# A change to a kernel

A Trainium2 kernel in raw Bass. Each change is traced through the code before it is run; then its result is given, and at the end why.

## The inputs

From the reference program:

~~~python
kernel_name = 'mk_seq_preln_d1_jaxref_r4_332231'
_drawn_inputs = setup_inputs
def setup_inputs(seed: int=0):
    np.random.seed(seed)
    _w = jnp.asarray
    def _L0_attn_setup():
        import jax, jax.numpy as jnp
        import numpy as np
        B, S, QD = (2, 1024, 512)
        H, D = (32, 64)
        INNER = H * D
        key = jax.random.key(seed)
        ks = jax.random.split(key, 6)
        scale = 1.0 / np.sqrt(QD)
        return {'hidden_states': jax.random.normal(ks[0], (B, S, QD), dtype=jnp.float32), 'Wq': jax.random.normal(ks[1], (QD, INNER), dtype=jnp.float32) * scale, 'Wk': jax.random.normal(ks[2], (QD, INNER), dtype=jnp.float32) * scale, 'Wv': jax.random.normal(ks[3], (QD, INNER), dtype=jnp.float32) * scale, 'Wo': jax.random.normal(ks[4], (INNER, QD), dtype=jnp.float32) * (1.0 / np.sqrt(INNER)), 'bo': jax.random.normal(ks[5], (QD,), dtype=jnp.float32) * 0.01}
    _L0_attn_in = _L0_attn_setup()
    def _L0_ffn_setup():
        import jax, jax.numpy as jnp
        import numpy as np
        E, TOP_K, D, H = (8, 2, 512, 352)
        B, S = (2, 512)
        key = jax.random.key(seed)
        ks = jax.random.split(key, 8)
        x = jax.random.normal(ks[0], (B, S, D), dtype=jnp.float32)
        gate_w = jax.random.normal(ks[1], (E, D), dtype=jnp.float32) * (1.0 / np.sqrt(D))
        gate_b = jax.random.normal(ks[2], (E,), dtype=jnp.float32) * 0.01
        bias = jnp.zeros((E,), dtype=jnp.float32)
        w1 = jax.random.normal(ks[3], (E, H, D), dtype=jnp.float32) * (1.0 / np.sqrt(D))
        b1 = jax.random.normal(ks[4], (E, H), dtype=jnp.float32) * 0.01
        w2 = jax.random.normal(ks[5], (E, D, H), dtype=jnp.float32) * (1.0 / np.sqrt(H))
        b2 = jax.random.normal(ks[6], (E, D), dtype=jnp.float32) * 0.01
        return {'x': x, 'gate_w': gate_w, 'gate_b': gate_b, 'bias': bias, 'w1': w1, 'b1': b1, 'w2': w2, 'b2': b2}
    _L0_ffn_in = _L0_ffn_setup()
    _d = {'L0_attn_hidden_states': _L0_attn_in['hidden_states'], 'L0_attn_Wq': _L0_attn_in['Wq'], 'L0_attn_Wk': _L0_attn_in['Wk'], 'L0_attn_Wv': _L0_attn_in['Wv'], 'L0_attn_Wo': _L0_attn_in['Wo'], 'L0_attn_bo': _L0_attn_in['bo'], 'L0_ffn_gate_w': _L0_ffn_in['gate_w'], 'L0_ffn_gate_b': _L0_ffn_in['gate_b'], 'L0_ffn_bias': _L0_ffn_in['bias'], 'L0_ffn_w1': _L0_ffn_in['w1'], 'L0_ffn_b1': _L0_ffn_in['b1'], 'L0_ffn_w2': _L0_ffn_in['w2'], 'L0_ffn_b2': _L0_ffn_in['b2']}
    _x0 = _d['L0_attn_hidden_states']
    _d['L0_attn_hidden_states'] = jax.random.normal(jax.random.fold_in(jax.random.key(seed), 1), (1, 2048, 512), dtype=_x0.dtype)
    del _x0
    return _d
def setup_inputs(seed=0):
    import zlib
    import numpy as np
    out = dict(_drawn_inputs(seed))
    spreads = {'L0_ffn_bias': (0.0, 0.1)}
    factors = {'L0_ffn_b1': 8.0, 'L0_ffn_b2': 8.0}
    for name, (base, spread) in spreads.items():
        noise = np.random.default_rng([zlib.crc32(name.encode()), seed]).standard_normal(out[name].shape)
        drawn = base * np.exp(spread * noise) if base else spread * noise
        out[name] = jnp.asarray(drawn.astype(out[name].dtype))
    for name, factor in factors.items():
        out[name] = (out[name] * factor).astype(out[name].dtype)
    return out
~~~

## The kernel

This version passes the check below. Parts that the changes do not touch are left out, as marked.

~~~python
from contextlib import ExitStack
import concourse.bass as bass
from concourse import mybir
F32 = mybir.dt.float32
F32R = mybir.dt.float32r
BF16 = mybir.dt.bfloat16
F16 = mybir.dt.float16
I32 = mybir.dt.int32
U32 = mybir.dt.uint32
ALU = mybir.AluOpType
ACT = mybir.ActivationFunctionType
AX_X = mybir.AxisListType.X
ds = bass.ds
P = 128
T = 2048
D = 512
INNER = 2048
HD = 64
NT = T // P
FB = D // P
# ... lines 21 to 25 left out
E = 8
H = 352
EH = E * H
HB = 3
HR = H - 2 * P
W1T = EH // P
# ... lines 32 to 34 left out
KB = 1024
BASE = 16512
def block_kernel(nc, x, Wq, Wk, Wv, Wo, bo, gate_w, gate_b, gbias, w1, b1, w2, b2, out):
    xnT_dram = nc.dram_tensor("xnT_dram", (NT, P, D), F32, kind="Internal").ap()
    xn2_dram = nc.dram_tensor("xn2_dram", (T + P, D), F32, kind="Internal").ap()
    def sb(name, cols, at, dt=F32, parts=P):
        assert at + (2 if dt in (BF16, F16) else 4) * cols <= 229344 - BASE, name
        return nc.alloc_sbuf_tensor_at(name, [parts, cols], dt, offset=BASE + at)
# ... lines 43 to 69 left out
    WQ_HI, WQ_LO = (64, 104, 112, 96), (72, 80, 120, 88)
    wq_hi = [sb(f"wq_hi{c}", FB * CW, WQ_HI[c] * KB, F32R) for c in range(NC)]
    wq_lo = [sb(f"wq_lo{c}", FB * CW, WQ_LO[c] * KB, F32R) for c in range(NC)]
    qsT_hi = sb("qsT_hi", 2 * CW, 136 * KB, F32R)
    qsT_lo = sb("qsT_lo", 2 * CW, 140 * KB, F32R)
    q = sb("q", 2 * CW, 144 * KB)
    qs = sb("qs", 2 * CW, 148 * KB)
    xnT_in = sb("xnT_in", D, 168 * KB)
    x_in = sb("x_in", D, 170 * KB)
# ... lines 79 to 85 stand in the diff
    bd_hi = sb("bd_hi", P, M0 + 1024, F32R)
    bd_lo = sb("bd_lo", P, M0 + 2048, F32R)
    bo_b = sb("bo_b", D, M0 + 3072)
# ... lines 89 to 98 stand in the diff
    st6 = sb("st6", 6, M0 + 5856)
    mv = sb("mv", 2, M0 + 5888)
    rs = sb("rs", 5, M0 + 5920)
    nrm = sb("nrm", 3 * HC, M0 + 5952)
    top = sb("top", NT * E, M0 + 6048)
    topi = sb("topi", NT * E, M0 + 6560, U32)
    slot_token = sb("slot_token", TW, M0 + 7072, I32)
    slot_gate = sb("slot_gate", TW, M0 + 7232)
    tile_expert = sb("tile_expert", TW, M0 + 7392, I32)
    b1T = sb("b1T", HB * E, M0 + 7552)
    gidx = sb("gidx", 2, M0 + 7648, I32)
    sidx = sb("sidx", 2, M0 + 7680, I32)
    b2T = sb("b2T", FB * E, M0 + 7712)
    zero = sb("zero", D, 198 * KB)
    w1_hi = sb("w1_hi", FB * EH, 0, F32R)
# ... lines 114 to 120 stand in the diff
             184 * KB, 184 * KB + 5664]
    w2_in = [sb(f"w2_in{e}", FB * W2C, w2_at[e]) for e in range(E)]
    R0 = 88 * KB
    slot_val = sb("slot_val", 2 * NT * 3 * TW, R0, F32R)
    hot = sb("hot", 2 * NT * E, R0 + 15360)
    RH = 4
    row_hot = sb("row_hot", RH * P, M0 + 1024, F32R)
    slot_of = sb("slot_of", NT * E, M0 + 3072)
    prod = sb("prod", 2 * NT * E, M0 + 3584)
    mask = sb("mask", (NT + 1) * E, M0 + 4608, BF16)
# ... lines 131 to 142 left out
    before = sb("before", P, R2 + 864, BF16)
# ... lines 144 to 157 left out
    y = sb("y", 2 * D, M0 + 1024)
    with ExitStack() as ctx:
        def pb(name, n=1):
            return ctx.enter_context(nc.psum_tensor(name, [P, n * 512], F32))
        def sem(name):
            return ctx.enter_context(nc.semaphore(name))
        pA = pb("pA", 4)
        pK = pb("pK", 2)
# ... lines 166 to 172 stand in the diff
        s_wq = [sem(f"s_wq{i}") for i in range(NC)]
        xnT_stored = sem("xnT_stored")
        ident_ready = sem("ident_ready")
# ... lines 176 to 183 stand in the diff
        nsum_ready = sem("nsum_ready")
        nclip_ready = sem("nclip_ready")
        nrec_ready = sem("nrec_ready")
        score_sum = sem("score_sum")
        var_ready = sem("var_ready")
        sqrt_ready = sem("sqrt_ready")
        xn_ready = sem("xn_ready")
        xn_kept = sem("xn_kept")
# ... lines 192 to 221 left out
        qs_ready = sem("qs_ready")
        qsT_put = sem("qsT_put")
        qsT_hi_ready = sem("qsT_hi_ready")
        qsT_lo_ready = sem("qsT_lo_ready")
        o_put = sem("o_put")
        s_xin = sem("s_xin")
        xb_ready = sem("xb_ready")
        x2_ready = sem("x2_ready")
# ... lines 230 to 238 stand in the diff
        r_consts = sem("r_consts")
        top_done = sem("top_done")
        topi_done = sem("topi_done")
# ... lines 242 to 247 stand in the diff
        w_hi_ready = sem("w_hi_ready")
        w_lo_ready = sem("w_lo_ready")
        r_chain = sem("r_chain")
        gap_ready = sem("gap_ready")
        exp_ready = sem("exp_ready")
        mask_ready = sem("mask_ready")
        rank_put = sem("rank_put")
        vals_ready = sem("vals_ready")
# ... lines 256 to 275 left out
        w1_rows = w1.rearrange("e h d -> (e h) d")
        WSTEPS = W1T + E * HB
        def w_step(k, w1_to, w2_to):
            bank = pA[:, (k % 4) * 512:(k % 4 + 1) * 512]
            if k < W1T:
                return bank.rearrange("p (f n) -> p f n", f=FB), P, \
                    w1_to[:, :].rearrange("p (f n) -> p f n", f=FB)[:, :, k * P:(k + 1) * P]
            w = min(P, W2C - (k - W1T) % HB * P)
            return bank[0:w], w, w2_to[0:w, (k - W1T) * D:(k - W1T + 1) * D]
# ... lines 285 to 307 left out
            m(n + 2)
            pair(n + 3)
            project(3)
            put_qsT(2)
            kv(n + 3)
            put_q(3)
            m(n + 3)
        block = ctx.enter_context(nc.Block())
# ... lines 316 to 321 stand in the diff
        def _(sp):
            def load_wk(c):
                sp.dma_start(wk_in[:, :].rearrange("p (f n) -> p f n", f=FB),
                             Wk[:, c * CW:(c + 1) * CW].rearrange("(f p) n -> p f n", p=P)).then_inc(s_wk, 16)
            for g in range(4):
                for t in range(4 * g, 4 * g + 4):
# ... lines 328 to 336 stand in the diff
            for c in range(1, NC):
                sp.wait_ge(wk_hi_ready, c)
                sp.wait_ge(wk_lo_ready, c)
                load_wk(c)
            def load_wq(c):
                sp.dma_start(wk_in[:, :].rearrange("p (f n) -> p f n", f=FB),
                             Wq[:, c * CW:(c + 1) * CW].rearrange("(f p) n -> p f n", p=P)).then_inc(s_wq[c], 16)
            def load_pair(n, b):
# ... lines 345 to 357 left out
            with sp.Fori(1, NP // 2 - 2) as h:
# ... lines 359 to 366 left out
                    sp.wait_ge(wq_hi_ready, 2 * c)
                    sp.wait_ge(wq_lo_ready, 2 * c)
                    load_wq(c)
            sp.wait_ge(m_put, NP)
            sp.wait_ge(m_lo_ready, NP)
            sp.wait_ge(xnT_stored, 64)
            sp.dma_start(xnT_in[:, :], xnT_dram[2]).then_inc(s_xnTin, 16)
            sp.dma_start(x_in[:, :], x[0:P, :]).then_inc(s_xin, 16)
# ... lines 375 to 383 stand in the diff
                sp.wait_ge(xnT_hi_ready, t + (NC * NT + 2))
                sp.wait_ge(xnT_lo_ready, t + (NC * NT + 2))
                if not isinstance(t, int) or t + 2 < NT:
                    sp.dma_start(xnT_in[:, :], xnT_dram[ds(t + 2, 1)].rearrange("a p n -> (a p) n")).then_inc(s_xnTin, 16)
                sp.wait_ge(x2_ready, t)
                sp.dma_start(out[ds((t - 1) * P, P), :], x2[:, :]).then_inc(x2_stored, 16)
                sp.wait_ge(xb_ready, t + 1)
# ... lines 391 to 397 stand in the diff
            sp.dma_start(out[(NT - 2) * P:(NT - 1) * P, :], x2[:, :]).then_inc(x2_stored, 16)
# ... lines 399 to 406 stand in the diff
            sp.dma_start(xn2_dram[(NT - 1) * P:NT * P, :], xn2[:, :]).then_inc(xn2_stored, 16)
# ... lines 408 to 422 stand in the diff
            sp.wait_ge(x2_stored, 16 * NT)
            sp.wait_ge(dump_stored, 32)
        @block.gpsimd
        def _(pool):
            pool.memset(ident[:, :], 1.0).then_inc(pool_own, 1)
            pool.wait_ge(pool_own, 1)
            pool.affine_select(ident[:, :], ident[:, :], pattern=[[-1, P]], base=0, channel_multiplier=1,
                               compare_op=ALU.is_equal, fill=0.0).then_inc(ident_ready, 1)
            pool.memset(eps[:, :], EPS).then_inc(consts_ready, 1)
# ... lines 432 to 438 stand in the diff
            def link(ins):
                linked[0] += 1
                ins.then_inc(pool_link, 1)
                pool.wait_ge(pool_link, linked[0])
            def add_k(c, n, b):
                acc = kacc[:, ds(c * CW, CW)]
                pool.wait_ge(k_hi_ready, n + 1)
                if not (isinstance(n, int) and n == 0):
                    pool.wait_ge(kacc_done, n)
                pool.nop(nofuse=True)
                pool.tensor_tensor(acc, acc, f(k_hi[:, b * CW:(b + 1) * CW]), ALU.add).then_inc(pool_own, 1)
# ... lines 450 to 452 left out
                pool.tensor_tensor(acc, acc, f(k_lo[:, b * CW:(b + 1) * CW]), ALU.add).then_inc(kacc_done, 1)
# ... lines 454 to 461 left out
            with pool.Fori(1, NT // 2 - 2) as p:
# ... lines 463 to 465 left out
            with pool.Fori(NT // 2 - 2, NT // 2) as p:
                for b in range(2):
                    add_k(0, 2 * p + b, b)
            with pool.Fori(1, NC) as c:
                with pool.Fori(0, NT // 2) as p:
# ... lines 471 to 496 left out
            pool.wait_ge(s_xin, 16)
            pool.tensor_tensor(xb[:, :], x_in[:, :], bo_b[:, :], ALU.add).then_inc(xb_ready, 1)
            with pool.Fori(1, NT) as t:
                pool.wait_ge(s_xin, 16 * t + 16)
                pool.wait_ge(x2_ready, t)
                pool.tensor_tensor(xb[:, :], x_in[:, :], bo_b[:, :], ALU.add).then_inc(xb_ready, 1)
            pool.wait_ge(x2_ready, NT)
            pool.wait_ge(qs_ready, NC * NT)
# ... lines 505 to 515 stand in the diff
            pool.wait_ge(dump_stored, 32)
            def gather(i, b, first=False):
                if not first:
                    pool.wait_ge(gT_put, i - 1)
                pool.tensor_copy(gidx[:, b:b + 1], slot_token[:, ds(i, 1)]).then_inc(gidx_ready, 1)
                pool.wait_ge(gidx_ready, i + 1)
                pool.nop(nofuse=True)
                pool.indirect_dma_start(xg[:, b * D:(b + 1) * D], None, xn2_dram,
                                        bass.IndirectOffsetOnAxis(gidx[:, b:b + 1].bitcast(U32), 0)).then_inc(s_g[b], 16)
            def add_out(i, b, first=False):
                if not first:
# ... lines 527 to 531 left out
                pool.indirect_dma_start(out, bass.IndirectOffsetOnAxis(sidx[:, b:b + 1].bitcast(U32), 0),
                                        y[:, b * D:(b + 1) * D], None, compute_op=ALU.add).then_inc(s_add, 16)
# ... lines 534 to 538 left out
            with pool.Fori(1, NS // 2 - 1) as h:
# ... lines 540 to 546 left out
        def _(act):
            def split_wk(c):
                act.wait_ge(s_wk, 16 * c + 16)
                for b in range(FB):
                    i = nc.scalar.copy(wk_hi[:, (c * FB + b) * CW:(c * FB + b + 1) * CW],
# ... lines 552 to 556 left out
            def put_xnT(t):
                act.wait_ge(xnT_put, t + 1)
                nc.scalar.copy(xnT[:, ds(t * D, D)], pT[:, :]).then_inc(xnT_ready, 1)
            def split_xnT(n, t, b):
# ... lines 561 to 565 left out
                nc.scalar.copy(xnT_hi[:, b * D:(b + 1) * D], xnT[:, ds(t * D, D)]).then_inc(xnT_hi_ready, 1)
            def split_xn(n, t, b):
                if not (isinstance(n, int) and n < 2):
                    act.wait_ge(a_done, n - 1)
                nc.scalar.copy(xn_hi[:, b * D:(b + 1) * D], xn[:, ds(t * D, D)]).then_inc(xn_hi_ready, 1)
            def split_k(n, b):
                act.wait_ge(kproj_done, n + 1)
                if not (isinstance(n, int) and n < 2):
                    act.wait_ge(a_done, n - 1)
                    act.wait_ge(kacc_done, n - 1)
                nc.scalar.activation(k_hi[:, b * CW:(b + 1) * CW], pK[:, b * 512:(b + 1) * 512],
                                     ACT.Relu).then_inc(k_hi_ready, 1)
            def put_at(c):
                act.wait_ge(a_done, c * NT + NT)
                for b in range(2):
# ... lines 581 to 591 stand in the diff
                sqrt_var(t)
                if t >= 2:
                    put_xnT(t - 2)
                    split_xnT(t - 2, t - 2, t - 2)
            act.wait_ge(xn_kept, 1)
            split_xn(0, 0, 0)
            def chunk0_pair(p):
                for b in range(2):
# ... lines 600 to 614 left out
            with act.Fori(1, 6) as p:
# ... lines 616 to 621 left out
            def act_pair(n, j, b, jn=None):
                act.wait_ge(s_wv[b], jn)
                nc.scalar.copy(wv_hi[:, :], wv_in[:, b * D:(b + 1) * D])
                nc.scalar.copy(wo_hi[:, :], wo_in[:, b * D:(b + 1) * D])
                nc.scalar.copy(hl(at_hl)[:, :, 0:P], blocks(at)[:, :, j * P:(j + 1) * P])
                nc.scalar.copy(ks_hl[:, 0:P], kacc[:, ds(n * P, P)]).then_inc(c_hi_ready, 1)
            def act_kv(n):
                act.wait_ge(kv_put, n + 1)
                nc.scalar.copy(part[:, :].rearrange("p (a n) -> p a n", a=2), halves(pT)[:, :, P:2 * P]).then_inc(part_ready, 1)
                act.wait_ge(kv_ready, n + 1)
                for h in range(2):
                    s = slice(h * HD, (h + 1) * HD)
                    i = nc.scalar.copy(bd_hi[s, s], kvT[s, s])
                i.then_inc(kv_hi_ready, 1)
            def act_m(n):
                act.wait_ge(m_put, n + 1)
                nc.scalar.copy(m_hi[:, ds(n * D, D)], m_bank(n)).then_inc(m_hi_ready, 1)
# ... lines 639 to 642 left out
            def act_steps(c, j, last):
                for i in range(4):
                    n = c * NT + 4 * j + i
                    split_k(n, i % 2)
                    split_xnT(n + 2, (i - 2 if last and i >= 2 else 4 * j + (i + 2)), i % 2)
                    if not (isinstance(n, int) and n == NC * NT - 1):
                        split_xn(n + 1, (0 if last and i == 3 else 4 * j + (i + 1)), 1 - i % 2)
# ... lines 650 to 662 left out
            def half_wq(c, h):
                act.wait_ge(s_wq[c], 16)
                s = slice(h * 2 * CW, (h + 1) * 2 * CW)
                nc.scalar.copy(wq_hi[c][:, s], wk_in[:, s]).then_inc(wq_hi_ready, 1)
            with act.Fori(1, NC - 1) as c:
# ... lines 668 to 676 left out
            def act_q(m, c, first):
                act.wait_ge(q_put, m + 1)
                if not (first and c < 2):
                    act.wait_ge(qs_ready, m - 1)
                nc.scalar.activation(q[:, (c % 2) * CW:(c % 2 + 1) * CW], pK[:, (c % 2) * 512:(c % 2 + 1) * 512],
                                     ACT.Relu).then_inc(q_ready, 1)
            def act_qsT(m, b):
                act.wait_ge(qsT_put, m + 1)
                if not (isinstance(m, int) and m < 2):
                    act.wait_ge(o_put, m - 1)
                nc.scalar.copy(qsT_hi[:, b * CW:(b + 1) * CW], pA[:, (2 + b) * 512:(3 + b) * 512]).then_inc(qsT_hi_ready, 1)
            def act_qx(t, b):
# ... lines 689 to 697 stand in the diff
                act_qsT(c, c % 2)
            def wq_chunk(c):
                for h in range(2):
                    half_wq(c, h)
            start_q(lambda c: None, lambda n: act_pair(n, n % 4, n % 2, 32 * (n // 2) + 32), act_kv, act_m, put_q, put_qsT,
                    wq_chunk, lambda c: None)
            def act_tile(t, b):
                for c in range(NC):
                    m = 4 * t + c
# ... lines 707 to 718 stand in the diff
            act_tile(NT - 2, 0)
# ... lines 720 to 726 stand in the diff
                act.wait_ge(w_put, k + 1)
                src, rows, dst = w_step(k, w1_hi, w2_hi)
                nc.scalar.copy(dst, src).then_inc(w_hi_ready, 1)
            for k in range(7):
                w_hi(k)
            act.wait_ge(row_hot_used, 32)
            nc.scalar.copy(table[:, :], pX[:, 0:3 * TW]).then_inc(table_ready, 1)
            for k in range(7, WSTEPS):
                w_hi(k)
            def act_gT(i):
# ... lines 737 to 739 left out
                nc.scalar.copy(gT_hi[:, :], pT[:, :]).then_inc(gT_hi_ready, 1)
            def act_h(i):
# ... lines 742 to 744 left out
                nc.scalar.copy(h_in[:, :], pK[:, 0:H]).then_inc(h_ready, 1)
            def act_silu(i, e):
# ... lines 747 to 749 left out
                for b in range(HB):
                    w = min(P, H - b * P)
                    last = nc.scalar.activation(hT[0:w, b * P:(b + 1) * P], pX[0:w, b * P:(b + 1) * P], ACT.Silu,
                                                bias=b1T[0:w, ds(b * E + e, 1)])
                last.then_inc(hT_ready, 1)
            def act_tile_e(i, last=False):
                act_h(i)
                if not last:
# ... lines 758 to 762 left out
            act.wait_ge(w_put, WSTEPS)
            act_gT(0)
            act_tile_e(0)
            with act.Fori(1, NS - 1) as i:
# ... lines 767 to 769 left out
        def _(dve):
            def newton_rstd(n):
# ... lines 772 to 774 left out
                nc.vector.tensor_scalar(rs[:, 2:3], mv[:, 1:2], EPS, rs[:, 1:2], ALU.add, ALU.mult).then_inc(rstd_step, 1)
                dve.wait_ge(rstd_step, 4 * n + 2)
                nc.vector.tensor_scalar(rs[:, 3:4], rs[:, 2:3], rs[:, 1:2], -0.5, ALU.mult, ALU.mult).then_inc(rstd_step, 1)
                dve.wait_ge(rstd_step, 4 * n + 3)
                nc.vector.tensor_scalar(rs[:, 4:5], rs[:, 3:4], 1.5, rs[:, 1:2], ALU.add, ALU.mult).then_inc(rstd_step, 1)
# ... lines 780 to 785 left out
            def normalize(dst, src):
                return nc.vector.tensor_scalar(dst, src, mv[:, 0:1], rs[:, 4:5], ALU.subtract, ALU.mult)
# ... lines 788 to 816 left out
            def put_at(c):
                dve.wait_ge(a_done, c * NT + NT)
                for b in range(2, 4):
                    i = nc.vector.tensor_copy(at[:, b * CW:(b + 1) * CW], pA[:, b * 512:(b + 1) * 512])
# ... lines 821 to 842 left out
            with dve.Fori(1, 6) as p:
# ... lines 844 to 856 left out
            def dve_kv(n):
                dve.wait_ge(part_ready, n + 1)
                nc.vector.tensor_tensor(ksum[:, ds(n * P, P)], pT[:, 256:256 + P], part[:, P:2 * P], ALU.add)
                nc.vector.tensor_tensor(kvT[:, :], pT[:, 0:P], part[:, 0:P], ALU.add).then_inc(kv_ready, 1)
# ... lines 861 to 890 left out
            with dve.Fori(1, NC - 1) as c:
# ... lines 892 to 894 left out
            def dve_q(m, c):
# ... lines 896 to 899 left out
                nc.vector.tensor_tensor(qs[:, b * CW:(b + 1) * CW], q[:, b * CW:(b + 1) * CW], ksum[:, c * CW:(c + 1) * CW],
                                        ALU.mult).then_inc(qk_ready, 1)
                dve.wait_ge(qk_ready, m + 1)
                nc.vector.tensor_reduce(nrm[:, 0:HC], heads(qs[:, b * CW:(b + 1) * CW]), AX_X, ALU.add).then_inc(nsum_ready, 1)
# ... lines 904 to 908 left out
                nc.vector.tensor_tensor(heads(qs[:, b * CW:(b + 1) * CW]), heads(q[:, b * CW:(b + 1) * CW]),
                                        nrm[:, 2 * HC:3 * HC].unsqueeze(2).to_broadcast([P, HC, HD]),
                                        ALU.mult).then_inc(qs_ready, 1)
            def dve_qsT(m, b):
                dve.wait_ge(qsT_hi_ready, m + 1)
                s = slice(b * CW, (b + 1) * CW)
                lo(qsT_lo[:, s], pA[:, (2 + b) * 512:(3 + b) * 512], qsT_hi[:, s]).then_inc(qsT_lo_ready, 1)
            def dve_qx(t, b):
                dve.wait_ge(xnT_hi_ready, t + (NC * NT + 1))
                s = slice(b * D, (b + 1) * D)
                lo(xnT_lo[:, s], xnT_in[:, :], xnT_hi[:, s]).then_inc(xnT_lo_ready, 1)
            def residual(t):
                dve.wait_ge(o_put, 4 * t + 4)
                dve.wait_ge(xb_ready, t + 1)
                if not (isinstance(t, int) and t == 0):
                    dve.wait_ge(x2_stored, 16 * t)
                nc.vector.tensor_tensor(x2[:, :], pX[:, :], xb[:, :], ALU.add).then_inc(x2_ready, 1)
# ... lines 926 to 938 stand in the diff
                dve.nop(nofuse=True)
                nc.vector.max(top8[:, :], s).then_inc(top_done, 1)
                dve.wait_ge(top_done, t + 1)
                dve.nop(nofuse=True)
                nc.vector.max_index(topi8[:, :], top8[:, :], s).then_inc(topi_done, 1)
                nc.vector.tensor_copy(top[:, ds(t * E, E)], top8[:, :])
                dve.wait_ge(topi_done, t + 1)
                nc.vector.tensor_copy(topi[:, ds(t * E, E)], topi8[:, :]).then_inc(top_kept, 1)
# ... lines 947 to 952 left out
            def dve_tile(t, b, first=False):
                for c in range(NC):
                    m = 4 * t + c
                    if c == 2:
                        residual(t - 1)
                        dve.wait_ge(x2_ready, t)
                        stats(x2[:, :], t + (NT - 1))
                    dve_qsT(m - 1, (c - 1) % 2)
                    dve_q(m, c)
                    if c == 0 and not (isinstance(t, int) and t == NT - 1):
# ... lines 963 to 982 stand in the diff
                linked[0] += 1
                ins.then_inc(r_chain, 1)
                dve.wait_ge(r_chain, linked[0])
            def w_lo(k):
                dve.wait_ge(w_hi_ready, k + 1)
                src, rows, dst = w_step(k, w1_lo, w2_lo)
                hi = w_step(k, w1_hi, w2_hi)[2]
                nc.vector.tensor_tensor(dst, src, f(hi), ALU.subtract).then_inc(w_lo_ready, 1)
# ... lines 991 to 1004 left out
            v.tensor_tensor(mask[:, 0:NT * E], hot[:, 0:NT * E], hot[:, NT * E:2 * NT * E], ALU.add).then_inc(mask_ready, 1)
            dve.wait_ge(exp_ready, 1)
            link(v.tensor_scalar(ch[:, 0:16], ch[:, 16:32], 1.0, None, ALU.add))
            link(v.reciprocal(row(2)[:, 0:NT], ch[:, 0:16]))
            link(v.tensor_tensor(row(2)[:, NT:2 * NT], ch[:, 16:32], row(2)[:, 0:NT], ALU.mult))
# ... lines 1010 to 1014 left out
            n_e = pT[:, NT * E:(NT + 1) * E]
            c16 = cmp[:, 0:E * NT].rearrange("p (e k) -> p e k", e=E)
            link(v.tensor_tensor(c16, wide(n_e, NT), many(k128[:, :], E), ALU.is_gt))
            link(v.tensor_reduce(small[:, 0:E], c16, AX_X, ALU.add))
            link(v.tensor_tensor(by8(cmp[:, 0:E * E]), by8(tri8[:, :]), many(small[:, 0:E], E), ALU.mult))
            link(v.tensor_reduce(small[:, E:2 * E], by8(cmp[:, 0:E * E]), AX_X, ALU.add))
            link(v.tensor_tensor(small[:, 2 * E:3 * E], small[:, E:2 * E], small[:, 0:E], ALU.subtract))
            link(v.tensor_scalar(small[:, 2 * E:3 * E], small[:, 2 * E:3 * E], float(P), None, ALU.mult))
            link(v.tensor_tensor(by8(slot_of[:, :]), by8(pT[:, 0:NT * E]), many(small[:, 2 * E:3 * E], NT), ALU.add))
            for c in range(2):
                i = v.tensor_tensor(prod[:, c * NT * E:(c + 1) * NT * E], hot[:, c * NT * E:(c + 1) * NT * E],
                                    slot_of[:, :], ALU.mult)
            link(i)
            link(v.tensor_reduce(row(3), by8(prod[:, :]), AX_X, ALU.add))
# ... lines 1029 to 1036 left out
            v.tensor_tensor(sv[:, :, 0, :], th, wide(idp[:, :], TW), ALU.mult)
            link(v.tensor_tensor(sv[:, :, 1, :], th, wide(f(gate_hl[:, 0:32]), TW), ALU.mult))
            v.tensor_tensor(sv[:, :, 2, :], th, wide(f(gate_hl[:, 32:64]), TW), ALU.mult).then_inc(vals_ready, 1)
# ... lines 1040 to 1045 left out
            link(v.tensor_reduce(padt[:, 0:TW], by8(cmp[:, :]), AX_X, ALU.add))
# ... lines 1047 to 1050 left out
            link(v.tensor_scalar(padt[:, 0:TW], table[:, 0:TW], 0.0, pad[:, :], ALU.is_equal, ALU.mult))
            v.tensor_tensor(slot_gate[:, :], table[:, TW:2 * TW], table[:, 2 * TW:3 * TW], ALU.add)
            v.scalar_tensor_tensor(out=slot_token[:, :], in0=table[:, 0:TW], scalar=-1.0, in1=padt[:, 0:TW],
                                   op0=ALU.add, op1=ALU.add).then_inc(slots_ready, 1)
            for k in range(7, WSTEPS):
                w_lo(k)
            dve.wait_ge(w_put, WSTEPS)
            link(v.memset(hT[96:128, 2 * P:3 * P], 0.0))
            v.memset(hT[96:97, 2 * P:3 * P], 1.0).then_inc(hT_ones, 1)
            def dve_gT(i):
                dve.wait_ge(gT_hi_ready, i + 1)
                lo(gT_lo[:, :], pT[:, :], gT_hi[:, :]).then_inc(gT_lo_ready, 1)
# ... lines 1063 to 1069 left out
            def dve_y(i, b):
# ... lines 1071 to 1073 left out
                v.tensor_scalar(y[:, b * D:(b + 1) * D], pK[:, 512:1024], slot_gate[:, ds(i, 1)], None,
                                ALU.mult).then_inc(y_ready, 1)
# ... lines 1076 to 1081 left out
            with dve.Fori(1, NS // 2) as h:
# ... lines 1083 to 1088 left out
            dve_y(NS - 1, 0)
        @block.tensor
        def _(pe):
            def three(dst, lhs, rhs, start, stop):
                nc.tensor.matmul(dst, lhs[0], rhs[0], start=start, stop=False)
                nc.tensor.matmul(dst, lhs[0], rhs[1], start=False, stop=False)
                return nc.tensor.matmul(dst, lhs[1], rhs[0], start=False, stop=stop)
            def two(pair, at, n):
# ... lines 1097 to 1109 stand in the diff
                    pe.wait_ge(xnT_ready, t)
                for i in range(FB):
                    last = nc.tensor.transpose(pT[:, i * P:(i + 1) * P], xn_new[:, b * D + i * P:b * D + (i + 1) * P], ident[:, :])
                last.then_inc(xnT_put, 1)
            def project_k(n, c, b):
                pe.wait_ge(xnT_lo_ready, n + 1)
                if not (isinstance(n, int) and n < 2):
                    pe.wait_ge(k_lo_ready, n - 1)
                for i in range(FB):
                    last = three(pK[:, b * 512:(b + 1) * 512], two((xnT_hi, xnT_lo), b * D + i * P, P),
                                 two((wk_hi, wk_lo), c * (FB * CW) + i * CW, CW), i == 0, i == FB - 1)
                last.then_inc(kproj_done, 1)
            def accumulate_at(n, b, start=False, stop=False):
                pe.wait_ge(xn_lo_ready, n + 1)
                pe.wait_ge(k_lo_ready, n + 1)
                for i in range(FB):
                    last = three(pA[:, i * 512:(i + 1) * 512], two((xn_hi, xn_lo), b * D + i * P, P),
                                 two((k_hi, k_lo), b * CW, CW), start, stop)
                last.then_inc(a_done, 1)
# ... lines 1129 to 1141 left out
            with pe.Fori(1, 7) as p:
# ... lines 1143 to 1145 left out
            def pe_kv(n):
                pe.wait_ge(c_lo_ready, n + 1)
                for i in range(FB):
                    for w in (wv_hi, wv_lo):
                        nc.tensor.matmul(pT[:, 0:256], w[:, i * P:(i + 1) * P], at_hl[:, i * 256:(i + 1) * 256],
                                         start=i == 0 and w is wv_hi, stop=i == FB - 1 and w is wv_lo)
                nc.tensor.matmul(pT[:, 256:512], ones[:, :], ks_hl[:, :], start=True, stop=True).then_inc(kv_put, 1)
# ... lines 1153 to 1171 left out
            with pe.Fori(1, NC - 1) as c:
                pe_chunk(c)
            pe_chunk(NC - 1)
            def project_q(m, t, c, b):
# ... lines 1176 to 1181 left out
                for i in range(FB):
                    last = three(pK[:, (c % 2) * 512:(c % 2 + 1) * 512], two((xnT_hi, xnT_lo), b * D + i * P, P),
                                 two((wq_hi[c], wq_lo[c]), i * CW, CW), i == 0, i == FB - 1)
                last.then_inc(q_put, 1)
            def transpose_qs(m, b):
                pe.wait_ge(qs_ready, m + 1)
                if not (isinstance(m, int) and m < 2):
                    pe.wait_ge(qsT_lo_ready, m - 1)
                for j in range(CB):
                    i = nc.tensor.transpose(pA[:, (2 + b) * 512 + j * P:(2 + b) * 512 + (j + 1) * P],
                                            qs[:, b * CW + j * P:b * CW + (j + 1) * P], ident[:, :])
                i.then_inc(qsT_put, 1)
            def times_m(m, c):
                pe.wait_ge(qsT_lo_ready, m + 1)
                for j in range(CB):
# ... lines 1197 to 1213 stand in the diff
            def pe_tile(t, b):
# ... lines 1215 to 1228 stand in the diff
                    pe_tile(2 * h + b, b)
# ... lines 1230 to 1244 stand in the diff
                if k < W1T:
                    for b in range(FB):
                        i = nc.tensor.transpose(pA[:, bank + b * P:bank + (b + 1) * P],
                                                w1_in[k][:, b * P:(b + 1) * P], ident[:, :])
                else:
                    e, hb = divmod(k - W1T, HB)
                    if hb == 0:
                        pe.wait_ge(s_w2[e], 16)
                        pe.wait_ge(b2_put, e + 1)
                    w = min(P, W2C - hb * P)
                    for b in range(FB):
                        i = nc.tensor.transpose(pA[0:w, bank + b * P:bank + (b + 1) * P],
                                                w2_in[e][:, b * W2C + hb * P:b * W2C + hb * P + w], ident[:, :])
                i.then_inc(w_put, 1)
# ... lines 1259 to 1262 left out
            nc.tensor.matmul(pT[:, 0:(NT + 1) * E], before[:, :], mask[:, :], start=True, stop=False)
            for t in range(NT):
                n = NT - t
                i = nc.tensor.matmul(pT[:, (t + 1) * E:(NT + 1) * E].rearrange("p (n e) -> p n e", e=E), ones_b[:, :],
# ... lines 1267 to 1272 left out
            for a in range(2 * NT):
                pe.wait_ge(row_hot_ready, a + 1)
                nc.tensor.matmul(pX[:, 0:3 * TW], row_hot[:, a % RH * P:(a % RH + 1) * P],
# ... lines 1276 to 1279 left out
            def pe_gT(i, b):
# ... lines 1281 to 1283 left out
                for n in range(FB):
                    last = nc.tensor.transpose(pT[:, n * P:(n + 1) * P], xg[:, b * D + n * P:b * D + (n + 1) * P], ident[:, :])
                last.then_inc(gT_put, 1)
            def pe_h(i, e):
# ... lines 1288 to 1290 left out
                for n in range(FB):
                    last = three(pK[:, 0:H], two((gT_hi, gT_lo), n * P, P), two((w1_hi, w1_lo), e * H + n * EH, H),
                                 n == 0, n == FB - 1)
                last.then_inc(h_put, 1)
            def pe_hT(i):
# ... lines 1296 to 1298 left out
                for n in range(HB):
                    w = min(P, H - n * P)
                    last = nc.tensor.transpose(pX[0:w, n * P:(n + 1) * P], h_in[:, n * P:n * P + w], ident[:, :])
                last.then_inc(hT_put, 1)
            def pe_y(i, e):
# ... lines 1304 to 1306 left out
                for n in range(HB):
# ... lines 1308 to 1310 left out
                    last = three(pK[:, 512:1024], hs, (w2_hi[0:w, ds(at_, D)], w2_lo[0:w, ds(at_, D)]),
                                 n == 0, n == HB - 1)
                last.then_inc(y_put, 1)
# ... lines 1314 to 1325 left out
            with pe.Fori(1, NS // 2) as h:
# ... lines 1327 to 1354 left out
~~~

## The check

Each version is built for the chip and then run in the instruction-level simulator with its race detector on. The run must end, and the outputs must be finite and agree with the reference within bounds. A version can fail by a data race, a semaphore race, a deadlock, NaN or inf, wrong values, a read of memory that it has not written, or a refusal by the build. The simulator fills memory that was never written with NaN and refuses most reads of bytes that still belong to an earlier tile.

## Change 1, to the kernel above

~~~diff
--- before.py
+++ after.py
@@ -79,7 +79,9 @@
     xb = sb("xb", D, 172 * KB)
     x2 = sb("x2", D, 174 * KB)
     xn2 = sb("xn2", D, 176 * KB)
-    xn2T = sb("xn2T", D, 178 * KB)
+    gprod = [sb("gprod0", D, 178 * KB), sb("gprod1", D, 201 * KB)]
+    gw_b = sb("gw_b", 5 * D, 180 * KB)
+    gw_late = sb("gw_late", 3 * D, 190 * KB)
     M0 = 200 * KB
     ident = sb("ident", P, M0)
     ones = sb("ones", P, M0 + 512, F32R)
@@ -89,10 +91,8 @@
     scores = sb("scores", E, M0 + 5120)
     top8 = sb("top8", E, M0 + 5152)
     topi8 = sb("topi8", E, M0 + 5184, U32)
-    gwT = sb("gwT", FB * E, M0 + 5632)
     gb_b = sb("gb_b", E, M0 + 5760)
     gb2_b = sb("gb2_b", E, M0 + 5792)
-    gw_in = sb("gw_in", D, 166 * KB, parts=E)
     b1_in = sb("b1_in", H, 164 * KB, parts=E)
     b2_in = sb("b2_in", P, 162 * KB, parts=FB * E)
     eps = sb("eps", 1, M0 + 5824)
@@ -114,7 +114,7 @@
     w1_lo = sb("w1_lo", FB * EH, 44 * KB, F32R)
     w2_hi = sb("w2_hi", E * HB * D, 88 * KB, F32R)
     w2_lo = sb("w2_lo", E * HB * D, 136 * KB, F32R)
-    w1_at = [(n * KB) for n in (152, 154, 156, 158, 182, 184, 186, 188, 190, 192, 194, 134, 136, *range(104, 122, 2))]
+    w1_at = [(n * KB) for n in (152, 154, 156, 158, 190, 192, 194, *range(104, 122, 2), 134, 136, 182, 184, 186, 188)]
     w1_in = [sb(f"w1_in{k}", D, w1_at[k]) for k in range(W1T)]
     W2C = H + 1
     w2_at = [156 * KB, 156 * KB + 5664, 156 * KB + 2 * 5664, 156 * KB + 3 * 5664, 122 * KB, 122 * KB + 5664,
@@ -166,7 +166,9 @@
         pT = pb("pT", 1)
         pX = pb("pX", 1)
         s_x = [sem(f"s_x{i}") for i in range(4)]
+        s_b = sem("s_b")
         s_gw = sem("s_gw")
+        gw_put = sem("gw_put")
         s_wk = sem("s_wk")
         s_small = sem("s_small")
         s_wv = [sem(f"s_wv{i}") for i in range(2)]
@@ -176,8 +178,8 @@
         pool_own = sem("pool_own")
         pool_link = sem("pool_link")
         consts_ready = sem("consts_ready")
-        gwT_put = sem("gwT_put")
-        gwT_ready = sem("gwT_ready")
+        bT_put = sem("bT_put")
+        bT_ready = sem("bT_ready")
         bn_stats_done = sem("bn_stats_done")
         rstd_step = sem("rstd_step")
         qk_ready = sem("qk_ready")
@@ -230,9 +232,7 @@
         x2_stored = sem("x2_stored")
         xn2_ready = sem("xn2_ready")
         xn2_stored = sem("xn2_stored")
-        xn2T_put = sem("xn2T_put")
-        xn2T_ready = sem("xn2T_ready")
-        score_put = sem("score_put")
+        dots_done = sem("dots_done")
         score_ready = sem("score_ready")
         dump_stored = sem("dump_stored")
         zero_ready = sem("zero_ready")
@@ -242,6 +242,7 @@
         top_kept = sem("top_kept")
         s_w1a = sem("s_w1a")
         s_w1b = sem("s_w1b")
+        s_w1c = sem("s_w1c")
         s_w2 = [sem(f"s_w2{e}") for e in range(E)]
         b2_put = sem("b2_put")
         w_put = sem("w_put")
@@ -316,6 +317,7 @@
         f = lambda a: a.bitcast(F32)
         blocks = lambda a: a[:, :].rearrange("p (f n) -> p f n", f=FB)
         hl = lambda a: a[:, :].rearrange("p (f n) -> p f n", f=FB)
+        gw_bank = (pA[:, 0:512], pA[:, 512:1024], pT[:, :])
         m_bank = lambda n: pA[:, 0:512] if isinstance(n, int) and n >= NP - 4 else pX[:, :]
         halves = lambda a: a[:, :].rearrange("p (a n) -> p a n", a=2)
         @block.sync
@@ -328,9 +330,8 @@
                     sp.dma_start(xn[:, t * D:(t + 1) * D], x[t * P:(t + 1) * P, :]).then_inc(s_x[g], 16)
                 if g == 0:
                     load_wk(0)
-                    sp.dma_start(gw_in[:, :], gate_w).then_inc(s_gw, 16)
-                    sp.dma_start(b1_in[:, :], b1).then_inc(s_gw, 16)
-                    sp.dma_start(b2_in[:, :], b2.rearrange("e (f n) -> (e f) n", n=P)).then_inc(s_gw, 16)
+                    sp.dma_start(b1_in[:, :], b1).then_inc(s_b, 16)
+                    sp.dma_start(b2_in[:, :], b2.rearrange("e (f n) -> (e f) n", n=P)).then_inc(s_b, 16)
             sp.dma_start(bo_b[:, :], bo.partition_broadcast(P)).then_inc(s_small, 16)
             sp.dma_start(gb_b[:, :], gate_b.partition_broadcast(P)).then_inc(s_small, 16)
             sp.dma_start(gb2_b[:, :], gbias.partition_broadcast(P)).then_inc(s_small, 16)
@@ -375,9 +376,14 @@
             sp.wait_ge(zero_ready, 1)
             sp.dma_start(out[T:T + P, :], zero[:, :]).then_inc(dump_stored, 16)
             sp.dma_start(xn2_dram[T:T + P, :], zero[:, :]).then_inc(dump_stored, 16)
+            def load_w1(first, last, s_w1):
+                for k in range(first, last):
+                    sp.dma_start(w1_in[k][:, :], w1_rows[k * P:(k + 1) * P, :]).then_inc(s_w1, 16)
+            gw_rows = gate_w.rearrange("e d -> (e d)")
+            sp.dma_start(gw_late[:, :], gw_rows[5 * D:].partition_broadcast(P)).then_inc(s_gw, 16)
+            sp.dma_start(gw_b[:, :], gw_rows[0:5 * D].partition_broadcast(P)).then_inc(s_gw, 16)
             sp.wait_ge(wq_lo_ready, 2 * NC)
-            for k in range(11):
-                sp.dma_start(w1_in[k][:, :], w1_rows[k * P:(k + 1) * P, :]).then_inc(s_w1a, 16)
+            load_w1(0, 4, s_w1a)
             sp.wait_ge(xb_ready, 1)
             sp.dma_start(x_in[:, :], x[P:2 * P, :]).then_inc(s_xin, 16)
             def tile_io(t):
@@ -391,7 +397,10 @@
                 sp.dma_start(x_in[:, :], x[ds((t + 1) * P, P), :]).then_inc(s_xin, 16)
                 sp.wait_ge(xn2_ready, t)
                 sp.dma_start(xn2_dram[ds((t - 1) * P, P), :], xn2[:, :]).then_inc(xn2_stored, 16)
-            with sp.Fori(1, NT - 2) as t:
+            tile_io(1)
+            sp.wait_ge(gw_put, 1)
+            load_w1(4, 7, s_w1a)
+            with sp.Fori(2, NT - 2) as t:
                 tile_io(t)
             tile_io(NT - 2)
             sp.wait_ge(x2_ready, NT - 1)
@@ -399,8 +408,7 @@
             sp.wait_ge(xn2_ready, NT - 1)
             sp.dma_start(xn2_dram[(NT - 2) * P:(NT - 1) * P, :], xn2[:, :]).then_inc(xn2_stored, 16)
             sp.wait_ge(q_put, NC * NT)
-            for k in range(13, W1T):
-                sp.dma_start(w1_in[k][:, :], w1_rows[k * P:(k + 1) * P, :]).then_inc(s_w1b, 16)
+            load_w1(7, 16, s_w1b)
             sp.wait_ge(x2_ready, NT)
             sp.dma_start(out[(NT - 1) * P:NT * P, :], x2[:, :]).then_inc(x2_stored, 16)
             sp.wait_ge(xn2_ready, NT)
@@ -408,15 +416,15 @@
             def load_w2(e):
                 sp.dma_start(w2_in[e][:, :].rearrange("p (f n) -> p f n", f=FB)[:, :, 0:H],
                              w2[e].rearrange("(f p) n -> p f n", p=P)).then_inc(s_w2[e], 16)
-            for k in (11, 12):
-                sp.dma_start(w1_in[k][:, :], w1_rows[k * P:(k + 1) * P, :]).then_inc(s_w1b, 16)
+            load_w1(16, 18, s_w1c)
+            sp.wait_ge(dots_done, E * NT)
+            load_w1(18, W1T, s_w1c)
             sp.wait_ge(w_put, 4)
             sp.wait_ge(x2_stored, 16 * NT)
             sp.wait_ge(xn2_stored, 16 * NT)
-            sp.wait_ge(score_put, NT)
             for e in range(6):
                 load_w2(e)
-            sp.wait_ge(w_put, 11)
+            sp.wait_ge(w_put, W1T)
             for e in range(6, E):
                 load_w2(e)
             sp.wait_ge(s_add, 16 * NS)
@@ -432,7 +440,7 @@
             pool.memset(f(ones[:, :]), 1.0).then_inc(consts_ready, 1)
             pool.memset(f(bd_hi[:, :]), 0.0).then_inc(consts_ready, 1)
             pool.memset(f(bd_lo[:, :]), 0.0).then_inc(consts_ready, 1)
-            pool.wait_ge(gwT_ready, 1)
+            pool.wait_ge(bT_ready, 1)
             pool.memset(kacc[:, :], 0.0).then_inc(consts_ready, 1)
             pool.wait_ge(consts_ready, 5)
             linked = [0]
@@ -505,11 +513,11 @@
             pool.wait_ge(o_put, NC * NT)
             pool.wait_ge(x2_stored, 16 * NT)
             pool.wait_ge(xn2_stored, 16 * NT)
-            pool.wait_ge(score_put, NT)
+            pool.wait_ge(dots_done, E * NT)
             pool.wait_ge(w_put, 4)
             for e in range(E):
                 if e == 6:
-                    pool.wait_ge(w_put, 11)
+                    pool.wait_ge(w_put, W1T)
                 pool.tensor_copy(w2_in[e][:, :].rearrange("p (f n) -> p f n", f=FB)[:, :, H:H + 1],
                                  b2T[:, e * FB:(e + 1) * FB].unsqueeze(2)).then_inc(b2_put, 1)
             pool.wait_ge(slots_ready, 1)
@@ -581,11 +589,10 @@
                     i = nc.scalar.copy(at[:, b * CW:(b + 1) * CW], pA[:, b * 512:(b + 1) * 512])
                 i.then_inc(at_act, 1)
             act.wait_ge(consts_ready, 1)
-            act.wait_ge(gwT_put, 1)
-            nc.scalar.copy(gwT[:, :], pX[:, 0:FB * E])
+            act.wait_ge(bT_put, 1)
             nc.scalar.copy(b1T[:, 0:2 * E], pX[:, 32:32 + 2 * E])
             nc.scalar.copy(b1T[0:HR, 2 * E:3 * E], pX[0:HR, 32 + 2 * E:32 + 3 * E])
-            nc.scalar.copy(b2T[:, :], pX[:, 64:96]).then_inc(gwT_ready, 1)
+            nc.scalar.copy(b2T[:, :], pX[:, 64:96]).then_inc(bT_ready, 1)
             sqrt_var(0)
             split_wk(0)
             for t in range(1, 4):
@@ -689,9 +696,6 @@
                 act.wait_ge(q_put, 4 * t - 4)
                 act.wait_ge(s_xnTin, 16 * t - 16)
                 nc.scalar.copy(xnT_hi[:, b * D:(b + 1) * D], xnT_in[:, :]).then_inc(xnT_hi_ready, 1)
-            def act_xn2T(t):
-                act.wait_ge(xn2T_put, t + 1)
-                nc.scalar.copy(xn2T[:, :], pT[:, :]).then_inc(xn2T_ready, 1)
             def put_q(c):
                 act_q(c, c, True)
             def put_qsT(c):
@@ -707,12 +711,14 @@
                     act_q(m, c, False)
                     if c == 0 and not (isinstance(t, int) and t == NT - 1):
                         act_qx(t + 1, 1 - b)
-                    if c == 3:
-                        act_xn2T(t - 1)
                     act_qsT(m - 1, (c - 1) % 2)
                     if c == 2:
                         sqrt_var(NT + t - 1)
             act_tile(1, 1)
+            act.wait_ge(s_gw, 32)
+            for n in range(3):
+                i = nc.scalar.copy(gw_bank[n], gw_late[:, n * D:(n + 1) * D])
+            i.then_inc(gw_put, 1)
             with act.Fori(1, NT // 2 - 1) as h:
                 for b in range(2):
                     act_tile(2 * h + b, b)
@@ -720,7 +726,6 @@
             act_tile(NT - 1, 1)
             act_qsT(4 * NT - 1, 1)
             sqrt_var(2 * NT - 1)
-            act_xn2T(NT - 1)
             act.wait_ge(gap_ready, 1)
             nc.scalar.activation(ch[:, 16:32], ch[:, 0:16], ACT.Exp).then_inc(exp_ready, 1)
             def w_hi(k):
@@ -926,13 +931,20 @@
             def layernorm2(t):
                 newton_rstd(NT + t)
                 if not (isinstance(t, int) and t == 0):
-                    dve.wait_ge(xn2T_put, t)
                     dve.wait_ge(xn2_stored, 16 * t)
                 normalize(xn2[:, :], x2[:, :]).then_inc(xn2_ready, 1)
+            def dots(t, first, last):
+                dve.wait_ge(xn2_ready, t + 1)
+                for e in range(first, last):
+                    w = gw_b[:, e * D:(e + 1) * D] if e < 5 else gw_bank[e - 5]
+                    if not (isinstance(t, int) and t == 0 and e < 2):
+                        dve.wait_ge(dots_done, E * t + (e - 1))
+                    nc.vector.scalar_tensor_tensor(out=gprod[e % 2][:, :], in0=xn2[:, :], scalar=1.0, in1=w, op0=ALU.mult,
+                                                   op1=ALU.mult, accum_out=scores[:, e:e + 1]).then_inc(dots_done, 1)
             def put_scores(t):
-                dve.wait_ge(score_put, t + 1)
+                dve.wait_ge(dots_done, E * t + E)
                 s = scores[:, :]
-                nc.vector.tensor_tensor(s, pA[:, 0:E], gb_b[:, :], ALU.add).then_inc(score_sum, 1)
+                nc.vector.tensor_tensor(s, s, gb_b[:, :], ALU.add).then_inc(score_sum, 1)
                 dve.wait_ge(score_sum, t + 1)
                 nc.vector.tensor_tensor(s, s, gb2_b[:, :], ALU.add).then_inc(score_ready, 1)
                 dve.wait_ge(score_ready, t + 1)
@@ -963,20 +975,29 @@
                         dve_qx(t + 1, 1 - b)
                     if c == 2:
                         layernorm2(t - 1)
+                    if first and c == 3:
+                        dve.wait_ge(s_gw, 32)
+                    if c == 3:
+                        dots(t - 1, 0, 4)
                     if c == 0 and not first:
+                        dots(t - 2, 4, E)
+                    if c == 1 and not first:
                         put_scores(t - 2)
             dve_tile(1, 1, True)
+            dve.wait_ge(gw_put, 1)
             with dve.Fori(1, NT // 2 - 1) as h:
                 for b in range(2):
                     dve_tile(2 * h + b, b)
             dve_tile(NT - 2, 0)
             dve_tile(NT - 1, 1)
             dve_qsT(4 * NT - 1, 1)
+            dots(NT - 2, 4, E)
             put_scores(NT - 2)
             residual(NT - 1)
             dve.wait_ge(x2_ready, NT)
             stats(x2[:, :], 2 * NT - 1)
             layernorm2(NT - 1)
+            dots(NT - 1, 0, E)
             put_scores(NT - 1)
             linked = [0]
             def link(ins):
@@ -1097,13 +1118,11 @@
                 return (pair[0][:, at:at + n] if isinstance(at, int) else pair[0][:, ds(at, n)],
                         pair[1][:, at:at + n] if isinstance(at, int) else pair[1][:, ds(at, n)])
             pe.wait_ge(ident_ready, 1)
-            pe.wait_ge(s_gw, 48)
-            for b in range(FB):
-                nc.tensor.transpose(pX[:, b * E:(b + 1) * E], gw_in[:, b * P:(b + 1) * P], ident[0:E, 0:E])
+            pe.wait_ge(s_b, 32)
             for b in range(HB):
                 w = min(P, H - b * P)
                 nc.tensor.transpose(pX[0:w, 32 + b * E:32 + (b + 1) * E], b1_in[:, b * P:b * P + w], ident[0:E, 0:E])
-            nc.tensor.transpose(pX[:, 64:96], b2_in[:, :], ident[0:32, 0:32]).then_inc(gwT_put, 1)
+            nc.tensor.transpose(pX[:, 64:96], b2_in[:, :], ident[0:32, 0:32]).then_inc(bT_put, 1)
             def transpose_xn(t, b):
                 pe.wait_ge(xn_ready, t + 1)
                 if not (isinstance(t, int) and t == 0):
@@ -1197,17 +1216,6 @@
                     last = three(pX[:, :], two((qsT_hi, qsT_lo), (c % 2) * CW + j * P, P),
                                  two((m_hi, m_lo), (c * CB + j) * D, D), c == 0 and j == 0, c == NC - 1 and j == CB - 1)
                 last.then_inc(o_put, 1)
-            def transpose_xn2(t):
-                pe.wait_ge(xn2_ready, t + 1)
-                for b in range(FB):
-                    i = nc.tensor.transpose(pT[:, b * P:(b + 1) * P], xn2[:, b * P:(b + 1) * P], ident[:, :])
-                i.then_inc(xn2T_put, 1)
-            def gate(t):
-                pe.wait_ge(xn2T_ready, t + 1)
-                for b in range(FB):
-                    i = nc.tensor.matmul(pA[:, 0:E], xn2T[:, b * P:(b + 1) * P], gwT[:, b * E:(b + 1) * E],
-                                         start=b == 0, stop=b == FB - 1)
-                i.then_inc(score_put, 1)
             start_q(lambda c: project_q(c, 0, c, 0), lambda n: None, pe_kv, pe_m, lambda c: None,
                     lambda c: transpose_qs(c, c % 2), lambda c: None, lambda c: times_m(c, c))
             pe.wait_ge(m_lo_ready, NP)
@@ -1215,14 +1223,10 @@
                 for c in range(NC):
                     m = 4 * t + c
                     project_q(m, t, c, b)
-                    if c == 3:
-                        transpose_xn2(t - 1)
                     transpose_qs(m - 1, (c - 1) % 2)
                     if c == 2:
                         pe.wait_ge(x2_ready, t)
                     times_m(m - 2, (c - 2) % 4)
-                    if c == 3:
-                        gate(t - 1)
             pe_tile(1, 1)
             with pe.Fori(1, NT // 2) as h:
                 for b in range(2):
@@ -1230,15 +1234,15 @@
             transpose_qs(4 * NT - 1, 1)
             times_m(4 * NT - 2, 2)
             times_m(4 * NT - 1, 3)
-            transpose_xn2(NT - 1)
-            gate(NT - 1)
             def w_transpose(k):
                 if k == 0:
-                    pe.wait_ge(s_w1a, 16 * 11)
+                    pe.wait_ge(s_w1a, 16 * 7)
                     pe.wait_ge(score_ready, NT)
                     pe.wait_ge(qsT_lo_ready, NC * NT)
-                if k == 11:
-                    pe.wait_ge(s_w1b, 16 * 11)
+                if k == 7:
+                    pe.wait_ge(s_w1b, 16 * 9)
+                if k == 16:
+                    pe.wait_ge(s_w1c, 16 * 6)
                 if k >= 4:
                     pe.wait_ge(w_lo_ready, k - 3)
                 bank = (k % 4) * 512
~~~

### Trace

1. The hunks, in order.
   - SBUF: `xn2T`, `gwT` and `gw_in` go. `gprod0` (178 KB), `gprod1` (201 KB), `gw_b` (180 to 190 KB) and `gw_late` (190 to 196 KB) come.
   - `w1_at` is permuted.
   - Semaphores: `s_b`, `gw_put`, `bT_put`/`bT_ready`, `dots_done` and `s_w1c` are new. The xn2T and score_put ones go.
   - `gw_bank` names pA banks 0 and 1, and pT.
   - SP: loads b1/b2 on `s_b`, broadcasts gate_w on `s_gw`, and loads w1 in parts 0-3, 4-6, 7-15, 16-17 and 18-21. Tile 1 is peeled.
   - Pool: waits on `bT_ready`, `dots_done` and `w_put` of W1T.
   - ACT: the gwT copy and `act_xn2T` go; three copies into `gw_bank` come after tile 1.
   - DVE: `dots` is added, and `put_scores` moves to c == 1.
   - PE: loses the gate transposes and matmuls, and has new w1 waits.

2. Start-up. The two loads on `s_b` give 32, and PE waits for 32. `bT_put` goes to ACT, whose last copy raises `bT_ready`, and Pool waits for it before the kacc memset. `consts_ready` still gets its five increments (eps, ones, bd_hi, bd_lo, kacc). pX columns 0:32 are no longer written there, and the copy that read them is gone too.

3. w1 slots. The list has 4 + 3 + 9 + 2 + 4 = 22 entries, and W1T = 2816/128 = 22. Semaphore totals: `s_w1a` 4 + 3 = 7, waited at 16*7; `s_w1b` 9, waited at 16*9; `s_w1c` 2 + 4 = 6, waited at 16*6. Every wait is for the full total, so partial DMA increments cannot meet one early.

4. Do the w1 loads land on live bytes?
   - k = 0-3 (152-160 KB) keep the wait on `wq_lo_ready`.
   - k = 4-6 (190-196 KB) overwrite `gw_late` after `gw_put`. That increment sits on the last of three ACT copies, and ACT is strict FIFO.
   - k = 7-15 (104-122 KB) lie over `wq_hi[1]`, `wq_hi[2]` and the start of `wq_lo[2]`; `sp.wait_ge(q_put, NC * NT)` precedes them.
   - k = 17 lies on qsT_hi. It follows the wait `x2_ready` NT, which follows the last o_put.
   - k = 18-21 (182-190 KB) lie over `gw_b`; `sp.wait_ge(dots_done, E * NT)` precedes them.

5. w2 staging. Each tile takes 4*353*4 = 5648 bytes. `w2_in[3]` ends at 159744 + 16992 + 5648 = 182384, which is 112 bytes past the start of `gprod0` (182272). SP and Pool both wait `dots_done` of 128 before touching it. `w2_in[6]` and `[7]` (184 to about 195 KB) cover w1 slots 19-21 and 4-6. The wait rose from 11 to W1T, so all of those are transposed first.

6. Can that larger wait deadlock? w_put reaches 22 through PE steps 0-21. These need w1 loads, `w_lo_ready` and the routing work, but neither w2 nor `b2_put`. SP issues loads 18-21 before waiting `w_put` 4. PE step 22 needs `s_w2[0]` and `b2_put` 1. Pool supplies the latter at e = 0, before its W1T wait. Tile e = 6 starts at step 40. No cycle appears in the printed lines.

7. `gprod1` spans M0+1024 to M0+3072, over bd_hi and bd_lo. PE last reads those for the m products. DVE writes gprod1 in tile 1, c == 3. Reaching there requires q_put of tile 1, which PE issues after `pe.wait_ge(m_lo_ready, NP)`. row_hot later takes the same range on DVE, after `put_scores(NT - 1)` has waited for all dots.

8. Who else holds 180-196 KB? The previous code put w1_in at 182-196 KB during the q phase. SP's waits `m_put` and `m_lo_ready` of NP still precede the new loads, but `wq_lo_ready` of 2*NC no longer does. A wq staging buffer there would be hit. Slots 152-160 KB, which exactly fit the 8 KB wk_in, stay behind that wait, which suggests wk_in lives there. The declarations of wk_in, of the pair-phase buffers and of R2 are left out. So 180-182 KB, new in this phase, cannot be confirmed free.

9. PSUM. ACT fills `gw_bank` after `act_tile(1, 1)`. Bank 0 was last used by m_bank. ACT has passed q_put of 5, which follows PE's wait for `m_lo_ready` NP, so DVE's read is finished. pT was last used by pe_kv. ACT waited `kv_ready`, carried by the later DVE op. qsT uses banks 2 and 3, q uses pK and the output uses pX. With gate and transpose_xn2 removed, nobody writes banks 0, 1 or pT during tiles. Afterwards `w_transpose(0)` waits `score_ready` NT, and the pT rank matmul needs the mask, which depends on the scores.

10. First reads. `dots(0, 0, 4)` waits `s_gw` 32, exactly the two broadcasts, and reads gw_b 0-3. e = 4 reads gw_b's fifth row. e = 5-7 read the banks in tile 2, after `dve.wait_ge(gw_put, 1)`. gw_late holds rows 5, 6 and 7, matching `gw_bank[e - 5]`.

11. gprod reuse. For t = 1, e = 0 the wait is dots_done 7: e = 6 of tile 0, the last user of gprod0, is done. For e = 1 it is 8, so e = 7 is done. For e = 4 it is 8t + 3, so e = 2 is done. For t = 15, e = 7 it is 126, so e = 5 is done. For t = 0, e < 2 there is no earlier user.

12. xn2 and scores. In tile 2: c == 0 runs dots(0, 4, 8), c == 1 runs put_scores(0) waiting 8, c == 2 runs layernorm2(1), c == 3 runs dots(1, 0, 4). So xn2 is overwritten only after all eight reads. The scores columns are overwritten only after put_scores waited `topi_done`, past its last reader. A middle trip t = 9 gives dots(7, 4, 8), put_scores(7), layernorm2(8), dots(8, 0, 4). The tail runs dots(14, 4, 8), put_scores(14), layernorm2(15), dots(15, 0, 8), put_scores(15): 128 increments in all. The removed `xn2T_put` wait guarded PE's read of xn2, which is gone, and `xn2_stored` stays.

13. Could the peeled SP tile hang? `tile_io(1)` needs act_qx(2), dve_qx(2), x2_ready 1, xb_ready 2 and xn2_ready 1, all produced within tile 1. `gw_put` then needs ACT to finish tile 1 and `s_gw`, whose loads SP issued before. DVE in tile 1 needs nothing from ACT's tile 2. SP's next loads are not needed for that progress.

14. Operands. `scalar_tensor_tensor` has two SBUF inputs, both starting at partition 0, or one SBUF and one PSUM input, within the limit of one PSUM tensor. ACT's PSUM writes are fp32, 512 columns per bank. The Trainium skill ("DVE: scalar operands, raw-bit mode, write accounting and state across instructions") describes accumulators but not this instruction's `accum_out`; a row sum of fp32 products is the expected meaning. The product xn2*w summed in fp32 equals the former gate matmul, and both biases follow.

15. No fault follows from the printed lines. The riskiest access is the early broadcast into `gw_b` at 180 KB, whose previous tenant is unseen. For the weight banks in PSUM, `dve.wait_ge(gw_put, 1)` and `pe.wait_ge(score_ready, NT)` close both ends. The forecast is a pass, with a race over 180-182 KB as the main residual risk.

Verdict before the run: it passes the check (chance of passing: 80 in 100).

### Result

The version passed the check.

## Why change 1 passed

A near version failed with a data race:

~~~text
RaceCondition: Single-core race (core 0)
WRITE(gprod_93) without proper synchronization with prior op WRITE(gprod_93) which is DVE instruction #539, but this WRITE is only synchronized with DVE instructions through #537.
Prior Instruction I-2888 : DVE TensorScalarPtr wait:S[xn2_ready]>=1 out=[dt.float32@gprod_93_set:[[512, 128], [1, 512]], dt.float32@scores_101_set:[[8, 128], [1, 1]]] in=[dt.float32@xn2_92_set:[[512, 128], [1, 512]], 1, dt.float32@gw_b_94_set:[[2560, 128], [1, 512]]] op0=AluOpType.mult reverse0=False op1=AluOpType.mult reverse1=False apply_transpose=False is_tensor_scalar_addr=False is_scalar_tensor_tensor=True is_tensor_tensor_scan=False negate_second_output=False 
[cut]
~~~

From that version to this one (the hunks that bear on the fault; 2 others are left out):

~~~diff
--- before.py
+++ after.py
@@ -80,5 +80,5 @@
     x2 = sb("x2", D, 174 * KB)
     xn2 = sb("xn2", D, 176 * KB)
-    gprod = sb("gprod", D, 178 * KB)
+    gprod = [sb("gprod0", D, 178 * KB), sb("gprod1", D, 201 * KB)]
     gw_b = sb("gw_b", 5 * D, 180 * KB)
     gw_late = sb("gw_late", 3 * D, 190 * KB)
@@ -233,5 +233,5 @@
         xn2_ready = sem("xn2_ready")
         xn2_stored = sem("xn2_stored")
-        score_put = sem("score_put")
+        dots_done = sem("dots_done")
         score_ready = sem("score_ready")
         dump_stored = sem("dump_stored")
@@ -938,10 +938,10 @@
                 for e in range(first, last):
                     w = gw_b[:, e * D:(e + 1) * D] if e < 5 else gw_bank[e - 5]
-                    i = nc.vector.scalar_tensor_tensor(out=gprod[:, :], in0=xn2[:, :], scalar=1.0, in1=w, op0=ALU.mult,
-                                                       op1=ALU.mult, accum_out=scores[:, e:e + 1])
-                if last == E:
-                    i.then_inc(score_put, 1)
+                    if not (isinstance(t, int) and t == 0 and e < 2):
+                        dve.wait_ge(dots_done, E * t + (e - 1))
+                    nc.vector.scalar_tensor_tensor(out=gprod[e % 2][:, :], in0=xn2[:, :], scalar=1.0, in1=w, op0=ALU.mult,
+                                                   op1=ALU.mult, accum_out=scores[:, e:e + 1]).then_inc(dots_done, 1)
             def put_scores(t):
-                dve.wait_ge(score_put, t + 1)
+                dve.wait_ge(dots_done, E * t + E)
                 s = scores[:, :]
                 nc.vector.tensor_tensor(s, s, gb_b[:, :], ALU.add).then_inc(score_sum, 1)
~~~

The place most easily broken is the scratch output of `dots`. Its product is never read in the printed code, yet every one of the eight dot products per tile writes it. In the near version all of them wrote one `gprod`, and only the last of a full group incremented a semaphore. The message reports a DVE write to `gprod_93` that is synchronized only through DVE #537, while the prior write is #539. The prior instruction printed, I-2888, waits `xn2_ready>=1` and reads `gw_b_94`, so the pair is likely two neighbouring products of the first tile. The rule comes from the message: two DVE writes to the same bytes need a completion wait or an explicit drain between them, and order on the queue does not count.

This version has `gprod[e % 2]`, one `.then_inc(dots_done, 1)` per product and `dve.wait_ge(dots_done, E * t + (e - 1))`. That count means the product two before, the last user of the same buffer, has finished. For t = 1, e = 0 it is 7, which covers e = 6 of tile 0; the two writes without a wait (t = 0, e < 2) are the first into each buffer. `dve.wait_ge(dots_done, E * t + E)` also makes all eight accumulated columns complete before `put_scores` reads them.

The trace in hindsight. The forecast was right. Step 11 decided it: it recounted the `dots_done` waits (7, 8, 8t + 3 and 126) and found the previous writer of each buffer finished. Step 12 did the same for `xn2` and `scores`. Step 15 called the load into `gw_b` riskiest, while the near version's run shows the scratch write to be a live risk, which step 11 had already closed. Step 8 rested on left-out declarations and a guess that `wk_in` lies at 152 to 160 KB; the pass settles for the simulator that the early loads over 180 to 196 KB do not race. The accumulator meaning assumed in step 14 is likewise consistent with the checked values. Nothing here was run on a chip.

To carry over. When a change adds a run of Vector instructions that share a throwaway output, check that each write waits for the completion of the previous write to the same buffer, and recount the semaphore value for the first, wrap-around and last instruction.
